# A change to a kernel

A Trainium2 kernel in Tile for eight cores. Each change is traced through the code before it is run; then its result is given, and at the end why.

## The inputs

From the reference program:

~~~python
kernel_name = 'mk_sandwich_d1_jaxref_r8_66b27e'
_drawn_inputs = setup_float32
def setup_float32(seed: int=0):
    np.random.seed(seed)
    _w = jnp.asarray
    def _L0_attn_setup():
        import jax, jax.numpy as jnp
        import numpy as np
        H = 16
        HD = 64
        W = 128
        G = 32
        EPS = 1e-06
        NEG = -1e+30
        key = jax.random.key(0)
        ks = jax.random.split(key, 7)
        B, S, D = (1, 1024, 128)
        inner = H * HD
        s = 0.02
        return {'x': jax.random.normal(ks[0], (B, S, D), jnp.float32), 'norm_w': jnp.ones((D,), jnp.float32), 'w_q': jax.random.normal(ks[1], (D, inner), jnp.float32) * s, 'w_k': jax.random.normal(ks[2], (D, inner), jnp.float32) * s, 'w_v': jax.random.normal(ks[3], (D, inner), jnp.float32) * s, 'w_out': jax.random.normal(ks[4], (inner, D), jnp.float32) * s, 'scorer_w': jax.random.normal(ks[5], (D, 1), jnp.float32) * s, 'scorer_b': jnp.zeros((1,), jnp.float32)}
    _L0_attn_in = _L0_attn_setup()
    def _L0_ffn_setup():
        import jax, jax.numpy as jnp
        import numpy as np
        NUM_EXPERTS = 8
        CAPACITY = 80
        key = jax.random.key(0)
        ks = jax.random.split(key, 5)
        D, E, F = (128, NUM_EXPERTS, 512)
        inputs = jax.random.normal(ks[0], (2, 256, D), dtype=jnp.float32)
        gate_w = jax.random.normal(ks[1], (D, E), dtype=jnp.float32) * 0.02
        gate_b = jnp.zeros((E,), dtype=jnp.float32)
        w1 = jax.random.normal(ks[2], (E, D, F), dtype=jnp.float32) * 0.02
        b1 = jnp.zeros((E, F), dtype=jnp.float32)
        w2 = jax.random.normal(ks[3], (E, F, D), dtype=jnp.float32) * 0.02
        b2 = jnp.zeros((E, D), dtype=jnp.float32)
        return {'inputs': inputs, 'gate_w': gate_w, 'gate_b': gate_b, 'w1': w1, 'b1': b1, 'w2': w2, 'b2': b2}
    _L0_ffn_in = _L0_ffn_setup()
    _d = {'L0_attn_x': _L0_attn_in['x'], 'L0_attn_norm_w': _L0_attn_in['norm_w'], 'L0_attn_w_q': _L0_attn_in['w_q'], 'L0_attn_w_k': _L0_attn_in['w_k'], 'L0_attn_w_v': _L0_attn_in['w_v'], 'L0_attn_w_out': _L0_attn_in['w_out'], 'L0_attn_scorer_w': _L0_attn_in['scorer_w'], 'L0_attn_scorer_b': _L0_attn_in['scorer_b'], 'L0_ffn_gate_w': _L0_ffn_in['gate_w'], 'L0_ffn_gate_b': _L0_ffn_in['gate_b'], 'L0_ffn_w1': _L0_ffn_in['w1'], 'L0_ffn_b1': _L0_ffn_in['b1'], 'L0_ffn_w2': _L0_ffn_in['w2'], 'L0_ffn_b2': _L0_ffn_in['b2']}
    _x0 = _d['L0_attn_x']
    _d['L0_attn_x'] = jax.random.normal(jax.random.fold_in(jax.random.key(0), 1), (1, 2048, 128), dtype=_x0.dtype)
    del _x0
    return _d
def setup_float32(seed=0):
    import zlib
    import numpy as np
    out = dict(_drawn_inputs(seed))
    spreads = {'L0_attn_norm_w': (1.0, 0.2),
     'L0_ffn_gate_b': (0.0, 0.1),
     'L0_ffn_b1': (0.0, 0.1),
     'L0_ffn_b2': (0.0, 0.1)}
    factors = {'L0_attn_w_q': 3.087, 'L0_attn_w_k': 3.775}
    for name, (base, spread) in spreads.items():
        noise = np.random.default_rng([zlib.crc32(name.encode()), seed]).standard_normal(out[name].shape)
        drawn = base * np.exp(spread * noise) if base else spread * noise
        out[name] = jnp.asarray(drawn.astype(out[name].dtype))
    for name, factor in factors.items():
        out[name] = (out[name] * factor).astype(out[name].dtype)
    return out
def setup_inputs():
    return {k: jnp.asarray(v).astype(jnp.bfloat16) for k, v in setup_float32(0).items()}
~~~

## The kernel

This version passes the check below.

~~~python
import concourse.bass as bass
from concourse.libnrt import PhysicalAddress, get_dma_mask_from_physical, logical_to_physical_core_id
from concourse import mybir
F32 = mybir.dt.float32
F16 = mybir.dt.float16
BF = mybir.dt.bfloat16
I32 = mybir.dt.int32
ALU = mybir.AluOpType
ACTF = mybir.ActivationFunctionType
AX = mybir.AxisListType
N_ARMS = 512
SEND_ENGINES = (16, 8)
GROUPS = [list(range(8))]
NEG = -1.0e30
RL_LO = 1.0 / 6.0e4
RL_HI = 1.0 / 4.0e-5
TINY = 1.1754943508222875e-38
def input_shard_spec():
    return {"L0_attn_x": (None, ("core_a", "core_b", "hbm"), None)}
def kernel(tc, ins, outs):
    nc = tc.nc
    v, s, g, pe, sp = nc.vector, nc.scalar, nc.gpsimd, nc.tensor, nc.sync
    x = ins["L0_attn_x"][0]
    out = outs[0]
    with tc.sbuf_pool(name="sb", bufs=1) as sb, \
         tc.psum_pool(name="pa", bufs=3) as pa, \
         tc.psum_pool(name="pb", bufs=2) as pb, \
         tc.manual_schedule(engines={mybir.EngineType.PE, mybir.EngineType.Activation, mybir.EngineType.DVE}):
        def T(shape, dt, name):
            return sb.tile(shape, dt, name=name)
        def PA(shape, dt=F32):
            return pa.tile(shape, dt, name="A", tag="A")
        def PB(shape, dt=F32):
            return pb.tile(shape, dt, name="B", tag="B")
        def mm(o_, l_, r_, start, stop=True):
            return pe.matmul(o_, lhsT=l_, rhs=r_, start=start, stop=stop, skip_group_check=True)
        xp = T([128, 2, 128], BF, "xp")
        sp.dma_start(out=xp[:], in_=x.rearrange("(p t) d -> p t d", t=2))
        nwc = T([128, 1], BF, "nwc")
        nwr = T([128, 128], BF, "nwr")
        swr = T([128, 128], BF, "swr")
        s.dma_start(out=nwr[:], in_=ins["L0_attn_norm_w"][:].unsqueeze(0).to_broadcast([128, 128]))
        sp.dma_start(out=swr[:], in_=ins["L0_attn_scorer_w"][:, :].rearrange("d o -> o d").to_broadcast([128, 128]))
        s.dma_start(out=nwc[:], in_=ins["L0_attn_norm_w"][:].unsqueeze(1))
        s.preload_act_table_set("natural_log_exp_and_others")
        gw = T([128, 8], BF, "gw")
        sp.dma_start(out=gw[:], in_=ins["L0_ffn_gate_w"][:, :])
        wk = T([128, 1024], BF, "wk")
        wq = T([128, 1024], BF, "wq")
        wv = T([128, 1024], BF, "wv")
        sp.dma_start(out=wk[:], in_=ins["L0_attn_w_k"][:, :])
        s.dma_start(out=wq[:], in_=ins["L0_attn_w_q"][:, :])
        sp.dma_start(out=wv[:], in_=ins["L0_attn_w_v"][:, :])
        gbr = T([128, 8], BF, "gbr")
        wob = T([128, 8, 128], BF, "wob")
        sp.dma_start(out=wob[:], in_=ins["L0_attn_w_out"][:, :].rearrange("(c p) d -> p c d", p=128))
        sp.dma_start(out=gbr[:], in_=ins["L0_ffn_gate_b"][:].unsqueeze(0).to_broadcast([128, 8]))
        b1 = T([128, 512], BF, "b1")
        b2 = T([128, 2, 3, 128], BF, "b2")
        w1 = T([128, 8, 512], BF, "w1")
        w2 = T([128, 8, 4, 128], BF, "w2")
        eps5 = T([128, 1], F32, "eps5")
        g.memset(eps5[:], 1e-5)
        eps11 = T([128, 1], F32, "eps11")
        g.memset(eps11[:], 1e-11)
        warm_r = T([128, 512], F16, "warm_r")
        v.memset(warm_r[:], 0.0)
        one32 = T([128, 128], F32, "one32")
        v.memset(one32[:], 1.0)
        negt = T([128, 256], F32, "negt")
        v.memset(negt[:], -TINY)
        oneh = T([128, 128], F16, "oneh")
        v.memset(oneh[:], 1.0)
        oneb = T([128, 128], BF, "oneb")
        g.memset(oneb[:], 1.0)
        cand = T([16, 2, 66], F32, "cand")
        v.memset(cand[:], 0.0)
        kgbd = T([128, 8, 64], F16, "kgbd")
        v.memset(kgbd[:], 0.0)
        vg = T([128, 4, 65], F16, "vg")
        id32 = T([128, 128], F32, "id32")
        g.affine_select(out=id32[:], in_=one32[:], compare_op=ALU.is_equal, fill=0.0, base=0,
                        pattern=[[1, 128]], channel_multiplier=-1)
        idb = T([128, 128], BF, "idb")
        g.tensor_copy(out=idb[:], in_=id32[:])
        idh = T([128, 128], F16, "idh")
        g.tensor_copy(out=idh[:], in_=id32[:])
        tie = T([128, 2, 256], F32, "tie")
        for t in range(2):
            g.affine_select(out=tie[:, t], in_=negt[:], compare_op=ALU.is_gt, fill=0.0, base=t,
                            pattern=[[-1, 2], [-2, 128]], channel_multiplier=2)
        bias2 = T([128, 1], F32, "bias2")
        g.memset(bias2[:], -5.0)
        def iota32(shape, pattern, base, cm, name, dt=F32):
            t = T(shape, I32, name + "_i")
            g.iota(t[:], pattern=pattern, base=base, channel_multiplier=cm)
            f = T(shape, dt, name)
            g.tensor_copy(out=f[:], in_=t[:])
            return f
        z16 = T([128, 2, 129], F16, "z16")
        li_ = T([128, 2], I32, "li_")
        g.iota(li_[:], pattern=[[1, 2]], base=0, channel_multiplier=2)
        g.tensor_copy(out=z16[:, :, 128], in_=li_[:])
        pc_i = T([128, 1], I32, "pc_i")
        g.iota(pc_i[:], pattern=[[0, 1]], base=0, channel_multiplier=1)
        slot4 = iota32([128, 4, 32], [[0, 4], [1, 32]], 0, 0, "slot4")
        pid_i = T([1, 1], I32, "pid_i")
        wp = PA([128, 512])
        for _ in range(32):
            mm(wp[:, 0:128], warm_r[:, 0:128], warm_r[:, 0:128], True)
        def rsqrt(dst, src, scale, bias, name):
            ln = T([128, 2], F32, name)
            s.activation(out=ln[:], in_=src, func=ACTF.Ln, scale=scale, bias=bias)
            s.activation(out=dst, in_=ln[:], func=ACTF.Exp, scale=-0.5)
            return ln
        def stats(src, name):
            st = T([128, 2, 6], F32, name + "_st")
            mv = T([128, 2, 2], F32, name + "_mv")
            for t in range(2):
                v.bn_stats(out=st[:, t], in_=src[:, t])
            for t in range(2):
                v.bn_aggr(out=mv[:, t], in_=st[:, t])
            return mv
        xTp = PA([128, 256], BF)
        for t in range(2):
            pe.transpose(xTp[:, t * 128:(t + 1) * 128], in_=xp[:, t], identity=idb[:])
        mvx = stats(xp, "xp")
        rz = T([128, 2], F32, "rz")
        rsqrt(rz[:], mvx[:, :, 1], 1.0 + 1e-6, eps11[:, 0:1], "lnz")
        rx = T([128, 2], F32, "rx")
        rsqrt(rx[:], mvx[:, :, 1], 1.0, eps5[:, 0:1], "lnrx")
        ws = T([128, 128], F32, "ws")
        v.tensor_tensor(out=ws[:], in0=nwr[:], in1=swr[:], op=ALU.mult)
        nmr = T([128, 2], F32, "nmr")
        jk = [T([128, 256], F32, "jk0"), T([128, 256], F32, "jk1")]
        dot = T([128, 2], F32, "dot")
        for t in range(2):
            v.scalar_tensor_tensor(out=jk[t][:, 0:128], in0=xp[:, t], scalar=mvx[:, t, 0:1], in1=ws[:], op0=ALU.subtract,
                                   op1=ALU.mult, accum_out=dot[:, t:t + 1])
            if t == 0:
                v.scalar_tensor_tensor(out=nmr[:], in0=mvx[:, :, 0], scalar=-1.0, in1=rz[:], op0=ALU.mult, op1=ALU.mult)
        sc = T([128, 2], F32, "sc")
        v.tensor_tensor(out=sc[:], in0=dot[:], in1=rz[:], op=ALU.mult)
        for t in range(2):
            s.activation(out=z16[:, t, 0:128], in_=xp[:, t], func=ACTF.Identity, scale=rz[:, t:t + 1], bias=nmr[:, t:t + 1])
        nw32 = T([128, 1], F32, "nw32")
        v.tensor_copy(out=nw32[:], in_=nwc[:])
        rp1 = PB([128, 256])
        for t in range(2):
            pe.transpose(rp1[:, t * 128:(t + 1) * 128], in_=sc[:, t:t + 1].to_broadcast([128, 128]), identity=id32[:])
        hTp = PB([128, 256], F16)
        for t in range(2):
            pe.transpose(hTp[:, t * 128:(t + 1) * 128], in_=z16[:, t, 0:128], identity=idh[:])
        hT = T([128, 256], F16, "hT")
        gw32 = T([128, 8], F32, "gw32")
        g.tensor_copy(out=gw32[:], in_=gw[:])
        s.activation(out=hT[:].rearrange("d (p t) -> d t p", t=2), in_=hTp[:].rearrange("d (t p) -> d t p", t=2),
                     func=ACTF.Copy, scale=nw32[:, 0:1])
        xT = T([128, 256], BF, "xT")
        s.copy(out=xT[:], in_=xTp[:])
        def ranks(rp, col, name):
            rk = T([128, 2], F32, name)
            for b in range(2):
                rk_i = v.scalar_tensor_tensor(out=jk[b][:].rearrange("p (t q) -> p t q", t=2), in0=rp, scalar=col(b),
                                              in1=tie[:, b].rearrange("p (t q) -> p t q", t=2), op0=ALU.subtract,
                                              op1=ALU.is_gt, accum_out=rk[:, b:b + 1])
            ranks.last = rk_i
            return rk
        pid = g.partition_id()
        g.store(pid_i[0:1, 0:1], pid)
        for _ in range(8):
            mm(wp[:, 0:128], warm_r[:, 0:128], warm_r[:, 0:128], True)
        rk1 = ranks(rp1[:].rearrange("p (t q) -> p t q", t=2), lambda b: sc[:, b:b + 1], "rk1")
        oh1 = T([128, 2, 32], F16, "oh1")
        v.tensor_tensor(out=oh1[:], in0=slot4[:, 0].unsqueeze(1).to_broadcast([128, 2, 32]), in1=rk1[:].unsqueeze(2).to_broadcast([128, 2, 32]), op=ALU.is_equal)
        oh1s = T([128, 2, 32], F32, "oh1s")
        v.tensor_tensor(out=oh1s[:], in0=slot4[:, 0].unsqueeze(1).to_broadcast([128, 2, 32]), in1=rk1[:].unsqueeze(2).to_broadcast([128, 2, 32]), op=ALU.is_equal)
        sb_i = T([128, 1], I32, "sb_i")
        v.tensor_scalar(out=sb_i[:], in0=pc_i[:], scalar1=4, scalar2=8, op0=ALU.arith_shift_right, op1=ALU.arith_shift_left)
        sb_f = T([128, 1], F32, "sb_f")
        v.tensor_copy(out=sb_f[:], in_=sb_i[:])
        kT = T([128, 8, 256], F16, "kT")
        qT = T([128, 8, 256], F16, "qT")
        va = T([128, 2, 16, 65], F16, "va")
        g.memset(va[:, :, :, 64:65], 1.0)
        zero32 = T([128, 128], F32, "zero32")
        g.memset(zero32[:], 0.0)
        cmask = T([128, 128], BF, "cmask")
        last_first = g.affine_select(out=cmask[:], in_=zero32[:], compare_op=ALU.is_ge, fill=NEG,
                        base=0, pattern=[[1, 128]], channel_multiplier=-1)
        with tc.issue_after(last_first.ins):
            g.memset(b1[:], 0.0)
            ew = T([128, 8], F32, "ew")
            for e in range(8):
                g.memset(ew[:, e:e + 1], 2.0 ** -e)
            triI = T([128, 128], F16, "triI")
            g.affine_select(out=triI[:], in_=oneh[:], compare_op=ALU.is_ge, fill=0.0,
                            base=0, pattern=[[1, 128]], channel_multiplier=-1)
            triS = T([128, 128], F16, "triS")
            g.affine_select(out=triS[:], in_=oneh[:], compare_op=ALU.is_gt, fill=0.0,
                            base=0, pattern=[[1, 128]], channel_multiplier=-1)
            eoff = T([128, 2, 8], F16, "eoff")
            eo_i = T([128, 2, 8], I32, "eo_i")
            g.iota(eo_i[:], pattern=[[0, 2], [256, 8]], base=-1, channel_multiplier=0)
            eo_f = T([128, 2, 8], F32, "eo_f")
            g.tensor_copy(out=eo_f[:], in_=eo_i[:])
            g.tensor_scalar(out=eoff[:], in0=eo_f[:], scalar1=1.0 / 128.0, scalar2=None, op0=ALU.mult)
            cslot = iota32([128, 8, 80], [[256, 8], [1, 80]], 0, 0, "cslot", F16)
            e256 = iota32([128, 8], [[256, 8]], 0, 0, "e256")
        PT = T([128, 2, 2, 2, 512], F16, "PT")
        def project(wt, dst, c4, *evac):
            p = PA([128, 4, 256])
            for c in range(4):
                cc_ = c4 * 4 + c
                mm(p[:, c], wt[:, cc_ * 128:(cc_ + 1) * 128], hT[:], c % 2 == 0)
            n_ = 4 // len(evac)
            es_ = [f(out=dst[:, c4 * 4 + n_ * i:c4 * 4 + n_ * i + n_], in_=p[:, n_ * i:n_ * i + n_]) for i, f in enumerate(evac)]
            if len(es_) == 2:
                tc.declare_no_dep(es_[1].ins, es_[0].ins, reason="separate banks")
        sps = {}
        def score_mm(hf, w, warm=0):
            p = PA([128, 2, 512])
            for _ in range(warm):
                mm(p[:, 0], warm_r[:, 0:128], warm_r[:], True)
            sps[hf, w] = p
            for c in range(4):
                cc_ = hf * 4 + c
                for par in range(2):
                    sl = slice(64 * par, 64 * par + 64)
                    mm(p[:, par, c * 128:(c + 1) * 128], kT[sl, cc_, w * 128:(w + 1) * 128],
                       qT[sl, cc_, w * 128:(w + 1) * 128], c == 0)
        def score_exp(hf, w):
            s.activation(out=PT[:, w, hf], in_=sps[hf, w][:], func=ACTF.Exp, scale=0.125, bias=bias2[:, 0:1])
        def score_mask(hf, w):
            r_ = PT[:, w, hf].rearrange("p a (c q) -> p (a c) q", c=4)
            return g.affine_select(out=r_, in_=r_, compare_op=ALU.is_ge, fill=0.0, base=0, pattern=[[0, 8], [1, 128]], channel_multiplier=-1)
        vps = {}
        def value_mm(w, cs=(0, 1)):
            if w not in vps:
                vps[w] = PA([128, 1024])
            p = vps[w]
            for c in cs:
                mm(p[:, c * 512:(c + 1) * 512], hT[:, w * 128:(w + 1) * 128], wv[:, c * 512:(c + 1) * 512], True)
        def value_evac(w, c0, c1, evac):
            evac(out=va[:, w, c0:c1, 0:64], in_=vps[w][:].rearrange("p (h d) -> p h d", h=16)[:, c0:c1])
        project(wk, kT, 0, s.copy)
        project(wq, qT, 0, v.tensor_copy, s.copy)
        cpt = PB([128, 512])
        cp = cpt[0:16, 0:260].rearrange("p (b f) -> p b f", b=2)
        n = 0
        for b in range(2):
            for t in range(2):
                mm(cp[:, b, 0:129], oh1[:, t].rearrange("p (s b) -> p b s", b=2)[:, b], z16[:, t], n == 0, t == 1)
                n += 1
        for b in range(2):
            for t in range(2):
                mm(cp[:, b, 129:130], oh1s[:, t].rearrange("p (s b) -> p b s", b=2)[:, b], sc[:, t:t + 1], False, t == 1)
        for t in range(2):
            mm(cpt[:, 320:352], sc[:, t:t + 1].to_broadcast([128, 128]), oh1s[:, t], False, t == 1)
        gpp = PB([128, 3, 8])
        mm(gpp[:, 2], oneb[:], gw[:], True)
        for t in range(2):
            mm(gpp[:, t], xT[:, t * 128:(t + 1) * 128], gw[:], False)
        v.tensor_copy(out=cand[:].bitcast(F16)[:, :, 0:129], in_=cp[:, :, 0:129])
        v.tensor_copy(out=cand[:, :, 65:66], in_=cp[:, :, 129:130])
        candr = T([128, 32], F32, "candr")
        v.tensor_copy(out=candr[:], in_=cpt[:, 320:352])
        evs = T([128, 2, 66], F32, "evs")
        evr = T([128, 8, 32], F32, "evr")
        with tc.collective(replica_groups=GROUPS, shared_outs=[evs[:], evr[:]], sems=1) as cc:
            (recv,) = cc.sems
            inc = cc.remote_dma_broadcast_einops(evs[:].rearrange("p a b -> p (a b)"), cand[:].rearrange("p a b -> p (a b)"),
                                                 remote_sem=recv, repeat="R p f -> S (R p) f")
            inc += cc.remote_dma_broadcast_einops(evr[:], candr[:], remote_sem=recv, repeat="R p f -> S p R f")
            trig = [i for i in nc.cur_bb.bb.instructions if i.engine == mybir.EngineType.Pool][-1]
            cc.wait_inc(recv, inc, acquire=[evs[:], evr[:]])
        sg = T([128, 8], F32, "sg")
        v.tensor_copy(out=sg[:], in_=gpp[:, 2])
        nX8 = T([128, 2, 8], F32, "nX8")
        for t in range(2):
            v.scalar_tensor_tensor(out=nX8[:, t], in0=sg[:], scalar=mvx[:, t, 0:1], in1=gpp[:, t], op0=ALU.mult, op1=ALU.subtract)
        pid_f = T([1, 1], F32, "pid_f")
        v.tensor_copy(out=pid_f[:], in_=pid_i[:])
        project(wq, qT, 1, s.copy)
        project(wk, kT, 1, v.tensor_copy)
        score_mm(0, 0)
        score_exp(0, 0)
        pidp = PB([128, 1])
        mm(pidp[:], one32[0:1, :], pid_f[:], True)
        nXn = T([128, 2, 8], F32, "nXn")
        for t in range(2):
            v.tensor_scalar(out=nXn[:, t], in0=nX8[:, t], scalar1=rx[:, t:t + 1], scalar2=-1.0, op0=ALU.mult, op1=ALU.mult)
        own = T([128, 1], F32, "own")
        v.tensor_copy(out=own[:], in_=pidp[:])
        with tc.issue_after(trig):
            rel = T([128, 1], F32, "rel")
            v.scalar_tensor_tensor(out=rel[:], in0=own[:], scalar=-256.0, in1=sb_f[:], op0=ALU.mult, op1=ALU.add)
            posq = iota32([128, 256], [[1, 256]], 0, 0, "posq")
            g.memset(vg[:, :, 64:65], 1.0)
            ev = evs[:].bitcast(F16)
            rows = evr[:].rearrange("p r (q b) -> p b (r q)", b=2)
            rk2 = ranks(rows, lambda b: evs[:, b, 65:66], "rk2")
            rank2_i = ranks.last
            score_mask(0, 0)
            score_mm(0, 1)
            woTp = PB([128, 8, 128], BF)
            for c in range(8):
                pe.transpose(woTp[:, c], in_=wob[:, c], identity=idb[:])
            score_exp(0, 1)
            woT = T([128, 8, 128], BF, "woT")
            s.copy(out=woT[:], in_=woTp[:])
            score_mask(0, 1)
            oh2 = T([128, 2, 4, 32], F16, "oh2")
            v.tensor_tensor(out=oh2[:].rearrange("p b j k -> p b (j k)"),
                            in0=slot4[:].rearrange("p j k -> p (j k)").unsqueeze(1).to_broadcast([128, 2, 128]),
                            in1=rk2[:].unsqueeze(2).to_broadcast([128, 2, 128]), op=ALU.is_equal)
            gi = T([128, 2], F16, "gi")
            v.tensor_scalar(out=gi[:], in0=ev[:, :, 128], scalar1=rel[:, 0:1], scalar2=None, op0=ALU.add)
            score_mm(1, 0)
            score_exp(1, 0)
            score_mask(1, 0)
            score_mm(1, 1, 3)
            score_exp(1, 1)
            last_mask = score_mask(1, 1).ins
            hgp = PB([128, 33])
            for b in range(2):
                mm(hgp[:, 0:32], ev[:, b, 0:128], oh2[:, b, 0], b == 0, b == 1)
            for b in range(2):
                mm(hgp[:, 32:33], oh2[:, b].rearrange("p j k -> p (j k)"), gi[:, b:b + 1], False, b == 1)
            value_mm(0, [0])
            hg = T([128, 32], F16, "hg")
            v.tensor_scalar(out=hg[:], in0=hgp[:, 0:32], scalar1=nw32[:, 0:1], scalar2=None, op0=ALU.mult)
            gic = T([128, 1], F32, "gic")
            v.tensor_copy(out=gic[:], in_=hgp[:, 32:33])
            gmask = T([128, 256], BF, "gmask")
            v.tensor_scalar(out=gmask[:], in0=posq[:], scalar1=gic[:, 0:1], scalar2=NEG, op0=ALU.is_lt, op1=ALU.mult)
            kgp = PB([128, 8, 32])
            for c in range(8):
                mm(kgp[:, c], wk[:, c * 128:(c + 1) * 128], hg[:], c == 0)
            vgw = PB([128, 320])
            vgp = vgw[:, 0:256].rearrange("p (g d) -> p g d", g=4)
            wv4 = wv[:].rearrange("p (a g b d) -> p a b g d", a=2, g=4, b=2)
            for j in range(4):
                mm(vgp[32 * j:32 * j + 32], hg[:], wv4[:, j // 2, j % 2], True)
            wogp = vgw[:, 256:320].rearrange("p (c e) -> p c e", c=8)
            for c in range(8):
                mm(wogp[:, c], woT[:, c], gw[:], False)
            v.tensor_copy(out=kgbd[0:64, :, 0:32], in_=kgp[0:64])
            v.tensor_copy(out=kgbd[64:128, :, 32:64], in_=kgp[64:128])
            wog = T([128, 8, 8], F32, "wog")
            v.tensor_copy(out=wog[:], in_=wogp)
            wohl = T([128, 8, 16], BF, "wohl")
            PG = T([128, 4, 256], F16, "PG")
            gm2 = gmask[:].unsqueeze(1).to_broadcast([128, 2, 256])
            pgp = PA([128, 4, 256])
            for hf in range(2):
                mm(pgp[:, 2 * hf:2 * hf + 2], idb[:], gm2, True, False)
            value_mm(0, [1])
            for gg in range(4):
                for k in range(2):
                    mm(pgp[64 * k:64 * k + 64, gg], kgbd[:, gg + 4 * k], qT[:, gg + 4 * k], False)
            v_lo = v.tensor_copy(out=va[:, 0, 0:8, 0:64], in_=vps[0][:, 0:512].rearrange("p (h d) -> p h d", h=8))
            v_hi = s.copy(out=va[:, 0, 8:16, 0:64], in_=vps[0][:, 512:1024].rearrange("p (h d) -> p h d", h=8))
            tc.declare_no_dep(v_hi.ins, v_lo.ins, reason="separate banks")
            for w in range(2):
                sl = slice(w * 128, w * 128 + 128)
                s.activation(out=PG[:, :, sl], in_=pgp[:, :, sl], func=ACTF.Exp, scale=0.125, bias=bias2[:, 0:1])
            v.tensor_copy(out=vg[:, :, 0:64], in_=vgp)
            value_mm(1)
            v.tensor_copy(out=va[:, 1, 0:8, 0:64], in_=vps[1][:, 0:512].rearrange("p (h d) -> p h d", h=8))
            xc = T([128, 2, 128], F32, "xc")
            for t in range(2):
                g.tensor_scalar(out=xc[:, t], in0=xp[:, t], scalar1=mvx[:, t, 0:1], scalar2=None, op0=ALU.subtract)
            lnx = T([128, 2, 128], F32, "lnx")
            for t in range(2):
                with tc.issue_after(last_mask):
                    last_lnx = g.tensor_scalar(out=lnx[:, t], in0=xc[:, t], scalar1=rx[:, t:t + 1], scalar2=None, op0=ALU.mult)
            with tc.issue_after(last_lnx.ins):
                g.tensor_copy(out=wohl[:, :, 0:8], in_=wog[:])
                last_lnx = g.tensor_tensor(out=wohl[:, :, 8:16], in0=wog[:], in1=wohl[:, :, 0:8], op=ALU.subtract)
            o16 = T([128, 2, 1024], F16, "o16")
            rl = T([128, 2, 4, 4], F32, "rl")
            oT = [T([128, 4, 256], F16, f"oT{hf}") for hf in range(2)]
            pvt = {}
            pva = {}
            def pv_local(hf, w):
                if (hf, w) == (1, 0):
                    pvt[hf, w] = [PB([128, 260]), PB([128, 260])]
                else:
                    p = pva[hf, w] = PA([128, 2, 512])
                    pvt[hf, w] = [p[:, 0], p[:, 1]]
                for k in range(2):
                    for gg in range(4):
                        mm(pvt[hf, w][k][:, gg * 65:gg * 65 + 65], PT[:, w, hf, k, gg * 128:gg * 128 + 128], va[:, w, 8 * hf + 2 * gg + k], gg == 0, False)
            def pv_global(hf, w):
                for gg in range(4):
                    for k in range(2):
                        j = 2 * hf + k
                        sl = slice(32 * j, 32 * j + 32)
                        mm(pvt[hf, w][k][:, gg * 65:gg * 65 + 65], PG[sl, gg, w * 128:(w + 1) * 128], vg[sl, gg], False)
            def parts(hf, w):
                o_ = o16[:, w, hf * 512:(hf + 1) * 512].rearrange("p (g k d) -> p k g d", g=4, k=2)
                r_ = rl[:, w, hf * 2:hf * 2 + 2]
                if (hf, w) == (1, 0):
                    for k in range(2):
                        yield pvt[hf, w][k][:].rearrange("p (g d) -> p g d", g=4), r_[:, k], o_[:, k]
                else:
                    pv = pva[hf, w][:, :, 0:260].rearrange("p k (g d) -> p k g d", g=4)
                    yield pv, r_, o_
            def recip(hf, w):
                for pv, r_, o_ in parts(hf, w):
                    v.reciprocal(out=r_, in_=pv[..., 64])
            def normalise(hf, w):
                for pv, r_, o_ in parts(hf, w):
                    v.tensor_tensor(out=o_, in0=pv[..., 0:64], in1=r_.unsqueeze(len(r_.shape)).to_broadcast(list(o_.shape)), op=ALU.mult)
            def flip(hf, w, evac):
                tp = PA([128, 2, 1024], F16)[:, 0, 0:512].rearrange("p (c q) -> p c q", c=4) if (hf, w) == (1, 1) else PB([128, 4, 128], F16)
                for c in range(4):
                    cc_ = hf * 4 + c
                    pe.transpose(tp[:, c], in_=o16[:, w, cc_ * 128:(cc_ + 1) * 128], identity=idh[:])
                evac(out=oT[hf][:, :, w * 128:(w + 1) * 128], in_=tp[:])
            vxe = T([128, 2], F32, "vxe")
            v.tensor_scalar(out=vxe[:], in0=mvx[:, :, 1], scalar1=1.0 + 1e-5, scalar2=None, op0=ALU.add)
            pv_local(1, 0)
            pv_local(0, 0)
            pv_global(1, 0)
            pv_global(0, 0)
            recip(1, 0)
            v1_hi = s.copy(out=va[:, 1, 8:16, 0:64], in_=vps[1][:, 512:1024].rearrange("p (h d) -> p h d", h=8))
            raw = T([128, 2, 4, 64], F32, "raw")
            for k, (pv, r_, o_) in enumerate(parts(1, 0)):
                s.copy(out=raw[:, k], in_=pv[:, :, 0:64])
                with tc.issue_after(last_lnx.ins):
                    last_pool = g.tensor_tensor(out=o_, in0=raw[:, k], in1=r_.unsqueeze(2).to_broadcast([128, 4, 64]), op=ALU.mult)
            recip(0, 0)
            normalise(0, 0)
            oT2 = [o_[:].rearrange("p c (q t) -> p c t q", t=2) for o_ in oT]
            def residual():
                for t in range(2):
                    mm(a[:, t], id32[:], lnx[:, t], True, False)
            def project_out(hf, ts=(0, 1), readers=()):
                for t in ts:
                    for c in range(4):
                        m_ = mm(a[:, t], oT2[hf][:, c, t], wob[:, 4 * hf + c], False, hf == 1 and c == 3)
                        for r_ in readers:
                            tc.declare_no_dep(m_.ins, r_.ins, reason="separate banks")
            pv_local(0, 1)
            pv_global(0, 1)
            pv_local(1, 1)
            pv_global(1, 1)
            recip(0, 1)
            normalise(0, 1)
            recip(1, 1)
            flip(0, 0, s.copy)
            a_ = PA([128, 2, 512])
            a = a_[:, :, 0:128]
            residual()
            okc = T([128, 2], F16, "okc")
            rlf = rl[:].rearrange("p w k g -> p (w k g)")
            v.scalar_tensor_tensor(out=jk[0][:, 0:32], in0=rlf, scalar=RL_LO, in1=rlf, op0=ALU.max, op1=ALU.is_equal,
                                   accum_out=okc[:, 0:1])
            v.scalar_tensor_tensor(out=jk[1][:, 0:32], in0=rlf, scalar=RL_HI, in1=rlf, op0=ALU.min, op1=ALU.is_equal,
                                   accum_out=okc[:, 1:2])
            normalise(1, 1)
            flip(0, 1, s.copy)
            okp = a_[0:1, 0, 256:257]
            for k in range(2):
                mm(okp, okc[:, k:k + 1], oneh[:, 0:1], False, k == 1)
            mm(a_[0:1, 1, 256:257], wob[:, 0, 0:1], wob[:, 0, 0:1], False)
            bad = T([1, 1], I32, "bad")
            v.tensor_scalar(out=bad[:], in0=okp, scalar1=-1.0, scalar2=float(2 * 128 * 32), op0=ALU.mult, op1=ALU.add)
            flip(1, 0, v.tensor_copy)
            flip(1, 1, v.tensor_copy)
            project_out(0)
            engs = (mybir.EngineType.PE, mybir.EngineType.Activation, mybir.EngineType.DVE)
            unsafe = nc.values_load(bad[0:1, 0:1], min_val=0, max_val=2 * 128 * 32,
                                    skip_runtime_bounds_check_because="a count of at most 2 * 128 * 32")
            fb = PB([128, 480])
            fba = fb[:, 0:320].rearrange("p (k j) -> p k j", k=2)
            fbb = fb[:, 320:480]
            fbt = PB([128, 4, 128], F16)
            nmx = T([128, 2], F32, "nmx")
            sm = T([128, 4], F32, "sm")
            sms = T([128, 2], F32, "sms")
            mq = T([128, 160], F32, "mq")
            sS = T([128, 2, 160], F32, "sS")
            kf = T([128, 160], F16, "kf")
            qf = T([128, 128], F16, "qf")
            vf = T([128, 2, 64], F16, "vf")
            vgf = T([128, 64], F16, "vgf")
            p16 = T([128, 2, 128], F16, "p16")
            g16 = T([128, 128], F16, "g16")
            pT = T([128, 3, 128], F16, "pT")
            def shifted(w, hf, c4):
                ws_ = slice(w * 128, w * 128 + 128)
                cd = bass.ds(c4 + 4 * hf, 1)
                for k in range(2):
                    sl = slice(64 * k, 64 * k + 64)
                    v.tensor_copy(out=kf[sl, 128:160], in_=kgbd[sl, cd, 32 * k:32 * k + 32].rearrange("p a q -> p (a q)"))
                v.tensor_copy(out=kf[:, 0:128], in_=kT[:, cd, ws_].rearrange("p a q -> p (a q)"))
                s.copy(out=qf[:], in_=qT[:, cd, ws_].rearrange("p a q -> p (a q)"))
                s.copy(out=vf[:], in_=va[:, w, bass.ds(c4 * 2 + 8 * hf, 2), 0:64])
                s.copy(out=vgf[:], in_=vg[:, bass.ds(c4, 1), 0:64].rearrange("p a d -> p (a d)"))
                for k in range(2):
                    sl = slice(64 * k, 64 * k + 64)
                    mm(fba[:, k], qf[sl], kf[sl], k == 0)
                v.tensor_tensor(out=sS[:], in0=fba, in1=mq[:].unsqueeze(1).to_broadcast([128, 2, 160]), op=ALU.add)
                v.tensor_reduce(out=nmx[:], in_=sS[:], axis=AX.X, op=ALU.max)
                v.tensor_scalar(out=nmx[:], in0=nmx[:], scalar1=-0.125, scalar2=None, op0=ALU.mult)
                for k in range(2):
                    s.activation(out=p16[:, k], in_=sS[:, k, 0:128], func=ACTF.Exp, scale=0.125, bias=nmx[:, k:k + 1],
                                 accum_out=sm[:, k:k + 1])
                    g0 = 64 * hf + 32 * k
                    s.activation(out=g16[:, g0:g0 + 32], in_=sS[:, k, 128:160], func=ACTF.Exp, scale=0.125, bias=nmx[:, k:k + 1],
                                 accum_out=sm[:, 2 + k:3 + k])
                v.tensor_tensor(out=sms[:], in0=sm[:, 0:2], in1=sm[:, 2:4], op=ALU.add)
                v.reciprocal(out=sms[:], in_=sms[:])
                for k in range(2):
                    pe.transpose(fbt[:, k], in_=p16[:, k], identity=idh[:])
                pe.transpose(fbt[:, 2], in_=g16[:], identity=idh[:])
                s.copy(out=pT[:], in_=fbt[:, 0:3])
                for k in range(2):
                    j = 2 * hf + k
                    js = slice(32 * j, 32 * j + 32)
                    mm(fbb[:, 0:64], pT[:, k], vf[:, k], True, False)
                    mm(fbb[:, 0:64], pT[js, 2], vgf[js], False)
                    v.tensor_scalar(out=o16[:, w, bass.ds(c4 * 128 + (512 * hf + 64 * k), 64)], in0=fbb[:, 0:64],
                                    scalar1=sms[:, k:k + 1], scalar2=None, op0=ALU.mult)
            with tc.If(unsafe != 0, preferred_fallthrough_block=False):
                v.memset(g16[:], 0.0)
                for w in range(2):
                    ws_ = slice(w * 128, w * 128 + 128)
                    mm(fbb[:, 0:128], cmask[:], idb[:], True)
                    mm(fbb[:, 128:160], gmask[:, ws_], idb[:, 0:32], False)
                    s.copy(out=mq[:], in_=fbb[:, 0:160])
                    for hf in range(2):
                        with tc.For_i(0, 4, 1, hint_engines=engs) as c4:
                            shifted(w, hf, c4)
                        for c in range(4):
                            cc_ = hf * 4 + c
                            pe.transpose(fbt[:, c], in_=o16[:, w, cc_ * 128:(cc_ + 1) * 128], identity=idh[:])
                        s.copy(out=oT[hf][:, :, ws_], in_=fbt[:])
                residual()
                project_out(0)
            as_ = T([128, 2, 128], F32, "as_")
            sta = T([128, 2, 6], F32, "sta")
            readers = []
            for t in range(2):
                project_out(1, [t], readers)
                rd = [v.bn_stats(out=sta[:, t], in_=a[:, t]), s.copy(out=as_[:, t], in_=a[:, t])]
                if t:
                    tc.declare_no_dep(rd[0].ins, readers[1].ins, reason="separate banks")
                    tc.declare_no_dep(rd[1].ins, readers[0].ins, reason="separate banks")
                readers += rd
            with tc.issue_after(last_pool.ins):
                rid = iota32([128, 8, 8], [[1, 8], [0, 8]], 0, 0, "rid")
                rlow = T([128, 8, 8], F32, "rlow")
                g.tensor_scalar(out=rlow[:], in0=rid[:], scalar1=own[:, 0:1], scalar2=None, op0=ALU.is_lt)
                oall = [T([128, 4, 256], BF, f"oall{h}") for h in range(2)]
                sp.dma_start(out=b1[0:8], in_=ins["L0_ffn_b1"][:, :])
                after = mybir.DependencyInfo(mybir.DependencyClass.Sync, mybir.DependencyReason.DATA)
                for h in range(4):
                    ld = sp.dma_start(out=w1[:, 2 * h:2 * h + 2], in_=ins["L0_ffn_w1"][2 * h:2 * h + 2].rearrange("e d f -> d e f"))
                    tc.add_manual_dep(ld.ins, rank2_i.ins.name, after, reason="leave the queues to the exchange")
                for h in range(4):
                    ld = sp.dma_start(out=w2[:, 2 * h:2 * h + 2], in_=ins["L0_ffn_w2"][2 * h:2 * h + 2].rearrange("e (p c) d -> p e c d", c=4))
                    tc.add_manual_dep(ld.ins, rank2_i.ins.name, after, reason="leave the queues to the exchange")
                b2v = ins["L0_ffn_b2"][:, :].rearrange("(h e) d -> e h d", h=2)
                for i, r0, r1, e in ((0, 0, 96, 0), (0, 96, 128, 1), (1, 0, 64, 1), (1, 64, 128, 2), (2, 0, 32, 2), (2, 32, 128, 3)):
                    ld = sp.dma_start(out=b2[r0:r1, :, i], in_=b2v[e].unsqueeze(0).to_broadcast([r1 - r0, 2, 128]))
                    tc.add_manual_dep(ld.ins, rank2_i.ins.name, after, reason="leave the queues to the exchange")
                selx = T([128, 640], F16, "selx")
                sely = T([128, 640], F16, "sely")
                g.memset(selx[:], 1.0)
                g.affine_select(out=sely[:], in_=selx[:], compare_op=ALU.is_ge, fill=0.0, base=0,
                                pattern=[[1, 640]], channel_multiplier=-80)
                sel_i = g.affine_select(out=selx[:], in_=sely[:], compare_op=ALU.is_ge, fill=0.0, base=79,
                                        pattern=[[-1, 640]], channel_multiplier=80)
            segments = [(g_ // 4, 32 * (g_ % 4), 32 * (g_ % 4) + 32, g_ // 3, (0, 32, 48)[g_ % 3]) for g_ in range(12)]
            with tc.issue_after(sel_i.ins):
                prow_i = T([128, 2, 3], I32, "prow_i")
                for i, r0, r1, e, s0 in segments:
                    g.iota(prow_i[r0:r1, :, i], pattern=[[1024, 2]], base=256 * e + s0, channel_multiplier=1)
                prow = T([128, 2, 3], F32, "prow")
                g.tensor_copy(out=prow[:], in_=prow_i[:])
                for i, r0 in ((0, 64), (1, 32), (2, 0), (2, 96)):
                    g.memset(prow[r0:r0 + 16, :, i], -1.0)
        mva = T([128, 2, 2], F32, "mva")
        for t in range(2):
            v.bn_aggr(out=mva[:, t], in_=sta[:, t])
        wp = PB([128, 512])
        gap = PB([128, 2, 16])
        for t in range(2):
            for c in range(8):
                mm(gap[:, t], oT2[c // 4][:, c % 4, t], wohl[:, c], t == 0 and c == 0, c == 7)
        for k in range(3):
            mm(wp[:], warm_r[:, 0:128], warm_r[:], True)
        ra = T([128, 2], F32, "ra")
        rsqrt(ra[:], mva[:, :, 1], 1.0, eps5[:, 0:1], "lna")
        c2 = T([128, 2], F32, "c2")
        for t in range(2):
            c_ = v.scalar_tensor_tensor(out=jk[t][:, 0:128], in0=a[:, t], scalar=2.0 / 128.0, in1=xc[:, t], op0=ALU.mult, op1=ALU.mult,
                                        accum_out=c2[:, t:t + 1])
            tc.declare_no_dep(c_.ins, readers[3 - 2 * t].ins, reason="separate banks")
        gas = T([128, 2, 8], F32, "gas")
        v.tensor_tensor(out=gas[:], in0=nXn[:], in1=gap[:, :, 8:16], op=ALU.add)
        q1 = T([128, 2], F32, "q1")
        v.scalar_tensor_tensor(out=q1[:], in0=ra[:], scalar=-1e-5, in1=c2[:], op0=ALU.mult, op1=ALU.add)
        v.tensor_tensor(out=gas[:], in0=gas[:], in1=gap[:, :, 0:8], op=ALU.add)
        v1 = T([128, 2], F32, "v1")
        ng = T([128, 2, 8], F32, "ng")
        nL = T([128, 2, 8], F32, "nL")
        def center(t):
            v.scalar_tensor_tensor(out=ng[:, t], in0=sg[:], scalar=mva[:, t, 0:1], in1=gas[:, t], op0=ALU.mult, op1=ALU.subtract)
        v.tensor_tensor(out=v1[:], in0=q1[:], in1=ra[:], op=ALU.mult)
        center(0)
        v.tensor_tensor(out=v1[:], in0=v1[:], in1=vxe[:], op=ALU.add)
        center(1)
        r1 = T([128, 2], F32, "r1")
        rsqrt(r1[:], v1[:], 1.0, 0.0, "lnr")
        s.preload_act_table_set("gelu_apprx_tanh_and_others")
        for t in range(2):
            v.scalar_tensor_tensor(out=nL[:, t], in0=ng[:, t], scalar=ra[:, t:t + 1], in1=nX8[:, t], op0=ALU.mult, op1=ALU.add)
        u = T([128, 2, 128], F32, "u")
        nb = T([128, 2], F32, "nb")
        nbr = T([128, 2], F32, "nbr")
        nlg = T([128, 2, 8], F32, "nlg")
        g.tensor_tensor(out=u[:], in0=as_[:], in1=ra[:].unsqueeze(2).to_broadcast([128, 2, 128]), op=ALU.mult)
        u_i = g.tensor_tensor(out=u[:], in0=u[:], in1=xc[:], op=ALU.add)
        for t in range(2):
            v.scalar_tensor_tensor(out=nlg[:, t], in0=nL[:, t], scalar=r1[:, t:t + 1], in1=gbr[:], op0=ALU.mult, op1=ALU.subtract)
        v.scalar_tensor_tensor(out=nb[:], in0=mva[:, :, 0], scalar=-1.0, in1=ra[:], op0=ALU.mult, op1=ALU.mult)
        mn = T([128, 2], F32, "mn")
        v.tensor_reduce(out=mn[:], in_=nlg[:], axis=AX.X, op=ALU.min)
        v.tensor_tensor(out=nbr[:], in0=nb[:], in1=r1[:], op=ALU.mult)
        eqw = T([128, 2, 8], F32, "eqw")
        e2 = T([128, 2], F32, "e2")
        for t in range(2):
            v.scalar_tensor_tensor(out=eqw[:, t], in0=nlg[:, t], scalar=mn[:, t:t + 1], in1=ew[:], op0=ALU.is_equal, op1=ALU.mult,
                                   accum_out=e2[:, t:t + 1])
        m1 = T([128, 2, 8], F16, "m1")
        for t in range(2):
            v.tensor_scalar(out=m1[:, t], in0=eqw[:, t], scalar1=2.0, scalar2=e2[:, t:t + 1], op0=ALU.mult, op1=ALU.is_gt)
        t16 = T([128, 2, 128], F16, "t16")
        s.activation(out=t16[:, 0], in_=u[:, 0], func=ACTF.Identity, scale=r1[:, 0:1], bias=nbr[:, 0:1])
        with tc.issue_after(u_i.ins):
            g.tensor_scalar(out=t16[:, 1], in0=u[:, 1], scalar1=r1[:, 1:2], scalar2=nbr[:, 1:2], op0=ALU.mult, op1=ALU.add)
        w1v = w1[:].rearrange("p e (f c) -> p e c f", c=4)
        b1v = b1[:].rearrange("p (f c) -> p c f", c=4)
        hh = T([128, 16, 160], F16, "hh")
        yb = T([128, 6, 128], F16, "yb")
        hps, gelus = {}, {}
        def hbank(i):
            if i // 6 not in hps:
                hps[i // 6] = PA([128, 2, 512])
            n = 3 if i < 12 else 2
            return hps[i // 6][:, i % 6 // n], i % 6 % n
        def chunk(i):
            bank, at = hbank(i)
            return bank[:, at * 160:at * 160 + 160]
        def bias1(chunks):
            for i in chunks:
                mm(chunk(i), b1v[:, i % 4], selx[:, (i // 4) * 160:(i // 4) * 160 + 160], hbank(i)[1] == 0, False)
        def ffn1(chunks):
            for i in chunks:
                for k in range(2):
                    e = 2 * (i // 4) + k
                    m_ = mm(chunk(i)[:, k * 80:k * 80 + 80], w1v[:, e, i % 4], xd[:, e * 80:(e + 1) * 80], False)
                    for at, g_ in gelus.items():
                        if at // 6 == i // 6:
                            tc.declare_no_dep(m_.ins, g_.ins, reason="separate banks")
        def gelu(i, n):
            gelus[i] = s.activation(out=hh[:, i:i + n].rearrange("p a n -> p (a n)"), in_=hbank(i)[0][:, 0:160 * n], func=ACTF.Gelu_apprx_tanh)
        def ffn2(p):
            y2 = (PB if p == 0 else PA)([128, 2, 128])
            for m in range(2):
                h, i_ = divmod(2 * p + m, 3)
                for c in range(4):
                    for i, r0, r1, e, s0 in segments:
                        if i == i_:
                            e += 4 * h
                            at = (e % 2) * 80 + s0
                            mm(y2[r0:r1, m], hh[:, 4 * (e // 2) + c, at:at + r1 - r0], w2[:, e, c], m == 0 and c == 0, c == 3)
            v.tensor_tensor(out=yb[:, 2 * p:2 * p + 2], in0=y2[:], in1=b2[:].rearrange("p h i d -> p (h i) d")[:, 2 * p:2 * p + 2], op=ALU.add)
        bias1(range(16))
        for k in range(4):
            mm(wp[:], warm_r[:, 0:128], warm_r[:], True)
        cum = PB([128, 2, 8])
        mm(cum[:], oneh[:], eoff[:], True, False)
        mm(cum[:, 0], triI[:], m1[:, 0], False, False)
        mm(cum[:, 1], triI[:], m1[:, 0], False, False)
        mm(cum[:, 0], triS[:], m1[:, 1], False)
        mm(cum[:, 1], triI[:], m1[:, 1], False)
        cnt = PB([128, 8])
        for t in range(2):
            mm(cnt[:], oneh[:], m1[:, t], t == 0, t == 1)
        slot = T([128, 2], F32, "slot")
        for t in range(2):
            v.scalar_tensor_tensor(out=jk[t][:, 0:8], in0=cum[:, t], scalar=1.0, in1=m1[:, t], op0=ALU.mult, op1=ALU.mult,
                                   accum_out=slot[:, t:t + 1])
        srp = hps[2][:, :, 320:448]
        slot16 = T([128, 2], F16, "slot16")
        cnts = T([128, 8], F32, "cnts")
        s.copy(out=cnts[:], in_=cnt[:])
        s.copy(out=slot16[:], in_=slot[:])
        srow = T([128, 256], F16, "srow")
        oh = T([128, 2, 640], F16, "oh")
        cs_ = cslot[:].rearrange("p e j -> p (e j)")
        xd = T([128, 640], F16, "xd")
        def onehot(u_):
            for t in range(2):
                v.tensor_scalar(out=oh[:, t, u_ * 160:u_ * 160 + 160], in0=cs_[:, u_ * 160:u_ * 160 + 160], scalar1=slot[:, t:t + 1],
                                scalar2=None, op0=ALU.is_equal)
        def dispatch(u_, evac):
            xdp = PB([128, 160])
            for t in range(2):
                mm(xdp[:], t16[:, t], oh[:, t, u_ * 160:u_ * 160 + 160], t == 0, t == 1)
            evac(out=xd[:, u_ * 160:u_ * 160 + 160], in_=xdp[:])
        for u_ in range(3):
            onehot(u_)
        for t in range(2):
            mm(srp[:, t], slot16[:, t:t + 1].to_broadcast([128, 128]), idh[:], False)
        dispatch(0, s.copy)
        s.copy(out=srow[:].rearrange("p (t q) -> p t q", t=2), in_=srp)
        dispatch(1, v.tensor_copy)
        onehot(3)
        call = T([128, 8, 8], F32, "call")
        with tc.collective(replica_groups=GROUPS, shared_outs=[call[:]], sems=1) as cc:
            (recv,) = cc.sems
            inc = cc.remote_dma_broadcast_einops(call[:], cnts[:], remote_sem=recv, repeat="R p f -> S p R f")
            trig2 = [i for i in nc.cur_bb.bb.instructions if i.engine == mybir.EngineType.Pool][-1]
            cc.wait_inc(recv, inc, acquire=[call[:]])
        ffn1(range(3))
        gelu(0, 3)
        dispatch(2, v.tensor_copy)
        ffn1(range(3, 6))
        dispatch(3, v.tensor_copy)
        gelu(3, 3)
        ffn1(range(6, 9))
        gelu(6, 3)
        ffn1(range(9, 12))
        gelu(9, 3)
        ffn1(range(12, 14))
        gelu(12, 2)
        ffn1(range(14, 16))
        gelu(14, 2)
        cb = T([128, 6, 256], F16, "cb")
        with tc.issue_after(trig2):
            x1 = T([128, 2, 128], F32, "x1")
            for t in range(2):
                g.tensor_scalar(out=x1[:, t], in0=u[:, t], scalar1=nb[:, t:t + 1], scalar2=mvx[:, t, 0:1], op0=ALU.add, op1=ALU.add)
            for i in range(6):
                eng = g if i in (4, 5) else v
                cb_i = eng.tensor_scalar(out=cb[:, i], in0=srow[:], scalar1=prow[:, i // 3, i % 3:i % 3 + 1], scalar2=None, op0=ALU.is_equal)
        with tc.issue_after(cb_i.ins):
            for half in oall:
                g.memset(half[:].rearrange("p r f -> p (r f)").bitcast(F32), 0.0)
        s.preload_act_table_set("natural_log_exp_and_others")
        d = T([128, 2, 8], F32, "d")
        v.tensor_tensor(out=d[:], in0=nlg[:], in1=mn[:].unsqueeze(2).to_broadcast([128, 2, 8]), op=ALU.subtract)
        ex = T([128, 2, 8], F32, "ex")
        s.activation(out=ex[:], in_=d[:], func=ACTF.Exp, scale=-1.0)
        yp = None
        def combine(tiles):
            for i in tiles:
                for t in range(2):
                    mm(yp[:, t], cb[:, i, t * 128:(t + 1) * 128], yb[:, i], t == 0 and i == 0, i == 5)
        ffn2(0)
        cl = T([128, 8, 8], F32, "cl")
        v.tensor_tensor(out=cl[:], in0=call[:], in1=rlow[:], op=ALU.mult)
        off = T([128, 8], F32, "off")
        yp = PB([128, 2, 128])
        ffn2(1)
        v.tensor_reduce(out=off[:], in_=cl[:].rearrange("p r e -> p e r"), axis=AX.X, op=ALU.add)
        v.tensor_tensor(out=off[:], in0=off[:], in1=e256[:], op=ALU.subtract)
        ffn2(2)
        combine(range(6))
        gps = T([128, 2], F32, "gps")
        for t in range(2):
            v.scalar_tensor_tensor(out=jk[t][:, 0:8], in0=off[:], scalar=slot[:, t:t + 1], in1=m1[:, t], op0=ALU.add, op1=ALU.mult,
                                   accum_out=gps[:, t:t + 1])
        es = T([128, 2], F32, "es")
        v.tensor_reduce(out=es[:], in_=ex[:], axis=AX.X, op=ALU.add)
        keep = T([128, 2], F32, "keep")
        v.tensor_scalar(out=keep[:], in0=gps[:], scalar1=79.5, scalar2=None, op0=ALU.is_lt)
        epsg = T([128, 2], F32, "epsg")
        v.scalar_tensor_tensor(out=epsg[:], in0=es[:], scalar=1e-5, in1=es[:], op0=ALU.mult, op1=ALU.mult)
        mvy = stats(yp, "y")
        lny = T([128, 2], F32, "lny")
        for t in range(2):
            s.activation(out=lny[:, t:t + 1], in_=mvy[:, t, 1:2], func=ACTF.Ln, scale=1.0, bias=epsg[:, t:t + 1])
        ry = T([128, 2], F32, "ry")
        for t in range(2):
            s.activation(out=ry[:, t:t + 1], in_=lny[:, t:t + 1], func=ACTF.Exp, scale=-0.5)
        yc = T([128, 2, 128], F32, "yc")
        ob = T([128, 2, 128], BF, "ob")
        for t in range(2):
            v.tensor_scalar(out=yc[:, t], in0=yp[:, t], scalar1=mvy[:, t, 0:1], scalar2=keep[:, t:t + 1],
                            op0=ALU.subtract, op1=ALU.mult)
        for t in range(2):
            v.scalar_tensor_tensor(out=ob[:, t], in0=yc[:, t], scalar=ry[:, t:t + 1], in1=x1[:, t], op0=ALU.mult, op1=ALU.add)
        with tc.collective(replica_groups=GROUPS, shared_outs=[half[:] for half in oall], sems=2) as cc:
            for arm in tc.SwitchCoreId([mybir.EngineType.Pool], n=N_ARMS):
                rank = arm.logical % 8
                root = logical_to_physical_core_id(arm.logical - rank, arm.node_id_4, trn_type="TRN2")
                to = PhysicalAddress.from_phys(root, node_id=arm.node_id_4)
                mask = get_dma_mask_from_physical(int(arm) % 128, root)
                assert mask.bit_count() >= SEND_ENGINES[rank // 4]
                few = [e for e in range(16) if mask >> e & 1][:SEND_ENGINES[rank // 4]]
                for t in range(2):
                    cc.remote_dma(oall[rank // 4][:, rank % 4, t * 128:(t + 1) * 128], ob[:, t], remote_sem=cc.sems[rank // 4],
                                  pid=to.pnc, routing_id=to.rid, dma_engine_mask=sum(1 << e for e in few))
                if rank == 0:
                    for h in range(2):
                        cc.wait_inc(cc.sems[h], 8 * SEND_ENGINES[h], acquire=[oall[h][:]])
        orow = out[0].rearrange("(r p t) d -> p r (t d)", r=8, t=2)
        sp.dma_start(out=orow[:, 0:4], in_=oall[0][:])
        sp.dma_start(out=orow[:, 4:8], in_=oall[1][:])
~~~

## The check

Each version is built for the chip and then run in the instruction-level simulator with its race detector on. The run must end, and the outputs must be finite and agree with the reference within bounds. A version can fail by a data race, a semaphore race, a deadlock, NaN or inf, wrong values, a read of memory that it has not written, or a refusal by the build. The simulator fills memory that was never written with NaN and refuses most reads of bytes that still belong to an earlier tile. Tile gives a tile its slot at its first write; tiles of one tag take their slots in the order in which the code first writes them, while other ready work may be reordered; a deadlock over slots is found when the kernel is built. The race detector takes semaphore waits and drains, with what follows from them, as order. Queue order serves between TensorE's matmuls and transposes, except in the row-tile case below; on another engine it does not order a compute instruction's write after an earlier compute instruction's read, whatever the distance. It also counts as data races, when nothing orders them, two engines on one PSUM bank and 32-partition quadrant, reads included; two matmuls from different row tiles of one tiling mode into one bank and quadrant; and two Pool instructions in which different Q7 cores both read or both write the same 16 partitions, the cores being counted from each operand's start partition. A wait on an engine's compute instruction covers its earlier compute instructions. Most reads of SBUF or PSUM bytes last written under another tensor's name are refused, padding included.

## Change 1, to the kernel above

~~~diff
--- before.py
+++ after.py
@@ -12,7 +12,7 @@
 SEND_ENGINES = (16, 8)
 GROUPS = [list(range(8))]
 NEG = -1.0e30
-RL_LO = 1.0 / 6.0e4
+RL_LO = 1.0e4
 RL_HI = 1.0 / 4.0e-5
 TINY = 1.1754943508222875e-38
 def input_shard_spec():
~~~

### Trace

1. The diff has one hunk: `RL_LO = 1.0 / 6.0e4` becomes `RL_LO = 1.0e4`. It is an immediate of the first `okc` instruction on DVE. No buffer, bank, tag, shape or semaphore changes directly. What it can alter is `okc[:, 0:1]`, then `okp`, `bad`, the register `unsafe`, and so which side of `tc.If(unsafe != 0, ...)` runs.

2. Legality: `scalar=RL_LO` is still an fp32 immediate. `op0=ALU.max, op1=ALU.is_equal` counts elements with max(rl, RL_LO) == rl, that is rl >= RL_LO. The old bound was 1.67e-5 and the new one is 1e4; `RL_HI` stays 25000. The operand is legal.

3. Does any rl reach 1e4? `rl` is the reciprocal of `pv[..., 64]`, a sum of exp(0.125·q·k − 5) over causal local keys and selected global ones. With unit-RMS h, weight deviations near 0.062 and 0.0755 over 128 inputs give q about 0.70 and k about 0.85 per element, so 0.125·q·k over 64 dims has a deviation near 0.6. One key gives about e^-5 = 0.0067, and up to 160 keys give about 1. Thus rl is roughly 0.5 to 300 and almost none reach 1e4. Column 0 of `okc` is 0, column 1 is 32 per partition.

4. `okp` sums both columns over 128 partitions: 0 + 4096. `bad` = −4096 + 8192 = 4096, inside `max_val=2 * 128 * 32`. In the passing code both counts were 4096 and `bad` was 0. So the If body, skipped before, now executes. Its content decides the result.

5. Entry for w=0: `mm(fbb[:, 0:128], cmask[:], idb[:], True)` yields cmask transposed, 0 where query >= key, else −1e30. The `gmask` matmul with start False lands on columns whose bits the first one cleared, so it overwrites. `mq` is copied out. Everything is finite. `g16` is memset before use, so the columns not written for hf=0 are zero, not NaN.

6. Loop hf=0, c4=0: `kf` takes `kgbd[sl, cd, 32 * k:...]` and `kT[:, cd, ws_]`; `vf` takes heads 2·c4 + 8·hf and the next; `vgf` takes group c4. At c4=3, hf=1 the indices are chunk 7, heads 14 and 15, group 3: in bounds. Each source is written before the If. The indexing closes.

7. Then the score matmuls: `for k in range(2): ... mm(fba[:, k], qf[sl], kf[sl], k == 0)` with `sl = slice(64 * k, 64 * k + 64)`. k=0 contracts partitions 0–63 and k=1 contracts 64–127: row tiles 0 and 64 of one 64-row mode. Where do they write? `fb = PB([128, 480])` is 1920 bytes, one 2 KiB bank. `fba[:, 0]` is columns 0–159 and `fba[:, 1]` is 160–319, over all 128 partitions: the same bank and all four quadrants.

8. Is anything between the two? Both operands' producers (`v.tensor_copy` into `kf`, `s.copy` into `qf`) precede both matmuls, and the first matmul already needs them. No reader intervenes: `v.tensor_tensor(out=sS[:], in0=fba, ...)` follows the second. Only queue order remains. The Trainium skill's PSUM page says different row tiles may not access one bank at the same time and that software must synchronise them; its measurement found error 1004 at four or more columns. Here there are 160. Nothing closes this one.

9. Comparison with the main path: `score_mm` has the same 64-row split but writes `p[:, par, ...]` of a `[128, 2, 512]` F32 tile, one bank per `par`. `pv_global` sends each `k` to its own bank too. The fallback packs both halves into one bank.

10. The value matmuls: `pT[:, k]` has 128 rows and `pT[js, 2]` has 32, so those two are of different modes. The 32-row ones of k=0 and k=1 share `fbb`, but the DVE `tensor_scalar` reads `fbb` between them, and the start matmul of k=1 must wait for that read. That closes.

11. Values, timing set aside: `nmx` is −max/8, the exponentials are at most 1, `sms` is the reciprocal of a sum of at least 1, and `o16` is normalised. `residual()` restarts `a` with start True, then `project_out(0)` reruns with the new `oT`. That is the same softmax, so wrong values or NaN are not indicated by the arithmetic.

12. Weighing: the threshold makes the fallback certain, and its first `shifted` trip issues two adjacent 64-row matmuls from row tiles 0 and 64 into one bank and the same quadrants with no wait between. That is met first, on every schedule. No deadlock or unwritten read was found. The forecast is a data race on the `fba` bank.

Verdict before the run: it fails with a data race (chance of passing: 20 in 100).

### Result

The version failed with a data race.

~~~text
concourse.bass_interp.WorkerRaceCondition: Worker process crashed during simulation: 1 (exit code 1), 2 (exit code 1), 3 (exit code 1), 4 (exit code 1), 5 (exit code 1), 6 (exit code 1), 7 (exit code 1), 8 (exit code 1)
Worker 1 raised bass_rust.PsumBankConflict: PSUM bank conflict (core 0): PE WRITE(B_656) and the earlier PE WRITE(B_656) both use PSUM bank 7, partitions 0-31, and nothing orders them: the earlier instruction is PE instruction #495 and engine PE is only synchronized with PE instructions through #493. PSUM collision: two Tensor Engine matmuls from different row tiles (stationary operands at SBUF partitions 0 and 64, tiling mode 64x128) write the same PSUM bank quadrant (partitions 0-127 and 0-127) without ordering. The PE array runs different row tiles of one tiling mode concurrently; on trn2 t [cut]
Prior Instruction I-691 :  PE Matmult wait:S[DVE_88]>=66 out=[dt.float32@B_656_set:[[480, 128], [1, 160]]] in=[dt.float16@kf_663_set:[[160, 64], [1, 160]], dt.float16@qf_664_set:[[128, 64], [1, 128]]] start_tensor_calc=True stop_tensor_calc=True tile_size=(64, 128) tile_position=(0, 0) ldweights=False  layer=timed_kernel
Current Instruction I-692 :  PE Matmult out=[dt.float32@B_656_set+160:[[480, 128], [1, 160]]] in=[dt.float16@kf_663_set+10240:[[160, 64], [1, 160]], dt.float16@qf_664_set+8192:[[128, 64], [1, 128]]] start_tensor_calc=False stop_tensor_calc=True tile_size=(64, 128) tile_position=(64, 0) ldweights=False  update:S[PE_88]+=2 layer=timed_kernel
Prior Instruction Traceback:
File "kernel.py", line 538, in kernel
shifted(w, hf, c4)
File "kernel.py", line 506, in shifted
mm(fba[:, k], qf[sl], kf[sl], k == 0)
File "kernel.py", line 36, in mm
return pe.matmul(o_, lhsT=l_, rhs=r_, start=start, stop=stop, skip_group_check=True)
Current I
~~~

## Trying a fix

Steps 7 and 8 found this fault: PE instructions I-691 and I-692 are the `fba` matmuls for k=0 and k=1, row tiles 0 and 64 of mode 64x128, unordered in PSUM bank 7. They need separate banks; idle columns of both `a_` banks supply them.

~~~diff
--- before.py
+++ after.py
@@ -477,5 +477,5 @@
                                     skip_runtime_bounds_check_because="a count of at most 2 * 128 * 32")
             fb = PB([128, 480])
-            fba = fb[:, 0:320].rearrange("p (k j) -> p k j", k=2)
+            fba = a_[:, :, 320:480]
             fbb = fb[:, 320:480]
             fbt = PB([128, 4, 128], F16)
@@ -504,5 +504,5 @@
                 for k in range(2):
                     sl = slice(64 * k, 64 * k + 64)
-                    mm(fba[:, k], qf[sl], kf[sl], k == 0)
+                    mm(fba[:, k], qf[sl], kf[sl], True)
                 v.tensor_tensor(out=sS[:], in0=fba, in1=mq[:].unsqueeze(1).to_broadcast([128, 2, 160]), op=ALU.add)
                 v.tensor_reduce(out=nmx[:], in_=sS[:], axis=AX.X, op=ALU.max)
~~~

Each row tile now writes its own bank of `a_`, with its own start. No slot is added. The starts clear the written-bits of `a`, but the fallback calls `residual()` with start True and reruns `project_out(0)` before `a` is read; `okp` has already been consumed by `bad`. The columns 320 to 479 overlap neither. The remaining risk is a second fault in the fallback, which has not yet run past this point. Chance of passing: 79 in 100.

The patched version passed the check.

The run confirms that the fallback now completes and its outputs agree; the patched version was not run on a chip. The patch cures the fault and keeps the new bound. A wait between the two matmuls would also have served, so "They need separate banks" is too strong. Columns 0 to 319 of `fb` are now idle. The start flag of k=1 was not tested alone; without it, later trips would add to old scores in the second bank.

## Why change 1 failed

The deciding rule is in the message and on the Trainium skill's PSUM page: different row tiles of one tiling mode may not write one bank and quadrant at once, and queue order does not separate them. Before the change nothing in these lines was ordered either; they were protected only because `unsafe` was 0 and the body was skipped. A chip would be harmed: the page measured error 1004 at four or more columns, and here there are 160.

The trace in hindsight. The forecast was right, and by the right cause. Steps 4, 7 and 8 decided it.

Recounted: 480 × 4 = 1920 bytes; −4096 + 8192 = 4096.

Step 3's size of `rl` is an estimate; the result settles only that the branch was entered, not the exact count in step 4. Step 11's claim about the fallback's values was not run on the failing version, which stopped at the race; the patched version, with the same bound, passed the check.

To carry over. When a changed threshold makes a formerly skipped branch run, trace that branch as new code; in particular, check that matmuls from different row tiles of one tiling mode, here those contracting partitions 0–63 and 64–127, write different PSUM banks or different 32-partition quadrants of one bank, or have a wait or an explicit drain between them.
